# Start of the main loop: warm-up products removed from the tensor engine, the scalar engine's first supertile merged into the common supertile routine, and the vector engine's waits on the exponentiated row regrouped

A Trainium2 kernel in raw Bass, reviewed for correctness before it was run.

## The reference

~~~python
import numpy as np
import jax
import jax.numpy as jnp
def _softmax(x, axis=-1):
    return jax.nn.softmax(x, axis=axis)
def _gelu(x):
    return jax.nn.gelu(x, approximate=True)
def _silu(x):
    return jax.nn.silu(x)
def _sigmoid(x):
    return jax.nn.sigmoid(x)
def _layernorm(x, axis=-1, eps=1e-05):
    m = jnp.mean(x, axis=axis, keepdims=True)
    v = jnp.var(x, axis=axis, keepdims=True)
    return (x - m) / jnp.sqrt(v + eps)
def _scatter_add(tgt, idx, src, axis=0):
    return tgt.at[idx].add(src)
def _segment_sum(src, seg, n):
    return jax.ops.segment_sum(src, seg, n)
kernel_name = 'mk_adj_preln_d2_adj_r2_287347'
def setup_inputs(seed: int=0):
    np.random.seed(seed)
    _w = jnp.asarray
    def _rec_inputs():
        import jax
        import jax.numpy as jnp
        _gk = jax.random.key(seed)
        x = -0.0005207 + 1.001 * jax.random.normal(jax.random.fold_in(_gk, 1), (4096, 128), jnp.float32)
        _w = (1.0 + jnp.arange(4096, dtype=jnp.float32)) ** (-0.5)
        _w = _w / _w.mean()
        _pij = jnp.clip(0.000488281 * _w[:, None] * _w[None, :], 0.0, 1.0)
        _a = jax.random.uniform(jax.random.fold_in(_gk, 2), (4096, 4096)) < _pij
        _af = _a.astype(jnp.float32)
        adj = _af
        return (x, adj)
    x, adj = _rec_inputs()
    def _L0_gnn_setup():
        import jax, jax.numpy as jnp
        import numpy as np
        NEG_INF = -9000000000000000.0
        NEG_SLOPE = 0.2
        key = jax.random.key(seed)
        k1, k2, k3, k4 = jax.random.split(key, 4)
        N, d_in, d_out = (4096, 128, 128)
        x = jax.random.normal(k1, (N, d_in), dtype=jnp.float32)
        adj = jax.random.randint(k2, (N, N), 0, 2).astype(jnp.float32)
        W = jax.random.normal(k3, (d_in, d_out), dtype=jnp.float32) * (1.0 / np.sqrt(d_in))
        a = jax.random.normal(k4, (2 * d_out,), dtype=jnp.float32) * (1.0 / np.sqrt(2 * d_out))
        return {'x': x, 'adj': adj, 'W': W, 'a': a}
    _L0_gnn_all = _L0_gnn_setup()
    _L0_gnn_in = {k: v for k, v in _L0_gnn_all.items() if k in ('W', 'a')}
    del _L0_gnn_all
    def _L1_gnn_setup():
        import jax, jax.numpy as jnp
        import numpy as np
        N = 4096
        D = 128
        CUTOFF = 1.0
        MU = 1.0
        SIGMA = 0.5
        def sensitivity(r, mu, sigma):
            return jnp.exp(-(1.0 / r - 1.0 / mu) ** 2 / (2.0 * sigma * sigma))
        key = jax.random.key(seed)
        k_z, k_d, k_w = jax.random.split(key, 3)
        z = jax.random.normal(k_z, (N, D), dtype=jnp.float32)
        dist_matrix = jax.random.uniform(k_d, (N, N), dtype=jnp.float32) * 2.0 + 0.05
        W = jax.random.normal(k_w, (D, D), dtype=jnp.float32)
        B = jnp.zeros((D,), dtype=jnp.float32)
        return {'z': z, 'dist_matrix': dist_matrix, 'W': W, 'B': B}
    _L1_gnn_all = _L1_gnn_setup()
    _L1_gnn_in = {k: v for k, v in _L1_gnn_all.items() if k in ('W', 'B')}
    del _L1_gnn_all
    return {'x': x, 'adj': adj, 'L0_gnn_W': _L0_gnn_in['W'], 'L0_gnn_a': _L0_gnn_in['a'], 'L1_gnn_W': _L1_gnn_in['W'], 'L1_gnn_B': _L1_gnn_in['B']}
def reference(x, adj, L0_gnn_W, L0_gnn_a, L1_gnn_W, L1_gnn_B):
    import jax
    import jax.numpy as jnp
    def _L0_gnn_ref(x, adj, W, a):
        import jax, jax.numpy as jnp
        import numpy as np
        NEG_INF = -9000000000000000.0
        NEG_SLOPE = 0.2
        d_out = W.shape[1]
        Wh = x @ W
        e_src = Wh @ a[:d_out]
        e_dst = Wh @ a[d_out:]
        e = jax.nn.leaky_relu(e_src[:, None] + e_dst[None, :], NEG_SLOPE)
        N = Wh.shape[0]
        mask = (adj > 0) | jnp.eye(N, dtype=bool)
        e = jnp.where(mask, e, NEG_INF)
        alpha = jax.nn.softmax(e, axis=1)
        h = alpha @ Wh
        return h
    def _L1_gnn_ref(z, dist_matrix, W, B):
        import jax, jax.numpy as jnp
        import numpy as np
        N = 4096
        D = 128
        CUTOFF = 1.0
        MU = 1.0
        SIGMA = 0.5
        def sensitivity(r, mu, sigma):
            return jnp.exp(-(1.0 / r - 1.0 / mu) ** 2 / (2.0 * sigma * sigma))
        msg = z @ W + B
        sens = sensitivity(dist_matrix, MU, SIGMA)
        weights = jnp.where(dist_matrix < CUTOFF, sens, 0.0)
        return weights @ msg
    h = jnp.maximum(_layernorm(x, axis=-1), 0.0)
    x = x + _L0_gnn_ref(h, adj, L0_gnn_W, L0_gnn_a)
    h = jnp.maximum(_layernorm(x, axis=-1), 0.0)
    x = x + _L1_gnn_ref(h, adj, L1_gnn_W, L1_gnn_B)
    return x
_drawn_inputs = setup_inputs
def setup_inputs(seed=0):
    import zlib
    import numpy as np
    out = dict(_drawn_inputs(seed))
    spreads = {'L1_gnn_B': (0.0, 0.1)}
    factors = {}
    for name, (base, spread) in spreads.items():
        noise = np.random.default_rng([zlib.crc32(name.encode()), seed]).standard_normal(out[name].shape)
        drawn = base * np.exp(spread * noise) if base else spread * noise
        out[name] = jnp.asarray(drawn.astype(out[name].dtype))
    for name, factor in factors.items():
        out[name] = (out[name] * factor).astype(out[name].dtype)
    return out
~~~

## The kernel before

This version passed the check below.

Parts that the change does not touch are left out, as marked.

~~~python
import concourse.bass as bass
from concourse import mybir
from contextlib import ExitStack
REDUCE_MAX = bass.bass_isa.ReduceOp.max
N, D, P = 4096, 128, 128
NB = N // P
HR = 512
NH = N // HR
NS = NH // 2
KB = HR // P
CW = 1024
CPS = 2 * N // CW
AR = 4
GW = 4
GPC = CW // (GW * P)
GPS = N // (GW * P)
UPS = 2 * GPS
CR = 4
E1 = D + 1
E2 = D + 2
XO = 8
BPO = NB // XO
AQ = 4
BPQ = NB // AQ
WARM_BEFORE_SIGNS = 14
WARM_BEFORE_WEIGHTS = 12
MOMENTS_AHEAD = 3
TB = 4
WR = 2
MR = 2
POOL_STEPS = 12
G0_STEPS = 18
G1_STEPS = 6
RECIPROCAL_MAX = 1.0e18
TINY = 1.0e-30
EPS = 1e-5
SLOPE = 0.2
RANGE = 20.0
MASKED = -3.0e38
BELOW_ONE = 1.0 - 2.0 ** -24
def gnn_program(nc, x, adj, w0, a0, w1, b1, out):
    fp32, fp8, i32 = mybir.dt.float32, mybir.dt.float8e4, mybir.dt.int32
    ALU, ACT, AX = mybir.AluOpType, mybir.ActivationFunctionType, mybir.AxisListType
    adj_chunks = adj.rearrange("(s p k) (c n) -> s c p k n", k=KB, p=P, n=CW)
    adj_tiles = adj.rearrange("(s p k) n -> s k p n", p=P, k=KB)
    x_octants = x.rearrange("(o p k) d -> o p k d", p=P, k=KB)
    out_halves = out.rearrange("(s p k) d -> s p k d", k=KB, p=P)
    out_tiles = out.rearrange("(s p k) d -> s k p d", k=KB, p=P)
    adj_diagonal = [bass.AP(adj.tensor, adj.offset + k * (N + 1), [[KB * (N + 1), P], [HR * (N + 1), NH]])
                    for k in range(KB)]
    ctx = ExitStack()
    with ctx:
        def sb(name, shape, dt=fp32):
            return ctx.enter_context(nc.sbuf_tensor(name, shape, dt))
        def sem(name):
            return ctx.enter_context(nc.semaphore(name))
        ring = sb("adj_ring", [P, AR, KB * CW])
        x_sb = sb("x_sb", [P, NB, D])
        hT = sb("hT", [P, N])
        whe = sb("whe", [P, NB, E2])
        aw = sb("aw", [P, NB, E1])
        row = sb("row", [P, N])
        unmasked = sb("unmasked", [P, MR, GW, 2 * HR])
        weights = [hT[:, n * GW * HR:(n + 1) * GW * HR] for n in range(WR)]
        codes = sb("codes", [P, CR, KB * CW], fp8)
        summed = sb("summed", [P, 2, KB, E1])
        rden = sb("rden", [P, 2, KB])
        ident = sb("ident", [P, P])
        offdiag = sb("offdiag", [P, P])
        w0_sb = sb("w0_sb", [P, E2])
        w0T = sb("w0T", [P, D])
        a_sb = sb("a_sb", [P, 2])
        ones = sb("ones", [P, P])
        stats = sb("stats", [P, NB, 6])
        mv = sb("mv", [P, NB, 2])
# ... lines 76 to 88 left out
        neg_dmax = sb("neg_dmax", [P, 1])
        signs = sb("signs", [P, CPS])
        sizes = sb("sizes", [P, CPS])
        entries = sb("entries", [P, CPS // 2])
        excess = sb("excess", [P, 2, CPS // 2])
        excess_sum = sb("excess_sum", [P, CPS // 2])
        plain = sb("plain", [P, CPS // 2])
        plain_all = sb("plain_all", [P, 1])
        end_max = sb("end_max", [P, 1])
# ... lines 98 to 110 left out
        h2 = sb("h2", [P, D])
        h2T = sb("h2T", [P, D])
        code_words = codes[:, :, :].bitcast(fp32).rearrange("p c (k n) -> p c k n", k=KB)
        g_adj, g_score, g_weight, g_wT = (ring[:, n, :] for n in range(4))
        g_diag_d = unmasked[:, 0, 0, 0:KB * P]
        msg = aw[:, :, 0:D]
        def hn_block(b):
            return unmasked[:, b // 16, b % 16 // 4, b % 4 * P:(b % 4 + 1) * P]
        bank = [ctx.enter_context(nc.psum_tensor(f"bank{n}", [P, 512], fp32)) for n in range(8)]
        tr_bank = [bank[n][:, :].bitcast(fp8).rearrange("p (i e) -> p e i", e=GW) for n in range(TB)]
        def acc_of(h, k):
            return bank[4 + 2 * h + k // 2][:, (k % 2) * E1:(k % 2 + 1) * E1]
        w_loaded, a_loaded, diag_loaded = sem("w_loaded"), sem("a_loaded"), sem("diag_loaded")
        x_loaded = [sem(f"x_loaded{o}") for o in range(XO)]
        adj_ready = [sem(f"adj_ready{c}") for c in range(AR)]
        consts_set, ident_set = sem("consts_set"), sem("ident_set")
        w0T_done, w0T_copied, wa_done, wa_copied = (
            sem(n) for n in ("w0T_done", "w0T_copied", "wa_done", "wa_copied"))
        warmed, stats_set, moments_set, std_set, rstd_set, hn_done, hT_done, hT_copied = (
            sem(n) for n in ("warmed", "stats_set", "moments_set", "std_set", "rstd_set", "hn_done", "hT_done", "hT_copied"))
        whe_done, whe_copied, whe_last_copied, s_spread, s_row_low, s_row_high, row_set = (
            sem(n) for n in ("whe_done", "whe_copied", "whe_last_copied", "s_spread", "s_row_low", "s_row_high", "row_set"))
        ends_step, ends_reduced, dmax_set, a_set, q_set, aw_set, sd_set, pair_done, self_step = (
            sem(n) for n in ("ends_step", "ends_reduced", "dmax_set", "a_set", "q_set", "aw_set", "sd_set",
                             "pair_done", "self_step"))
        end_max_set = sem("end_max_set")
        transposed, unmasked_set, masked, mm_done, coded, summed_up = (
            sem(n) for n in ("transposed", "unmasked_set", "masked", "mm_done", "coded", "summed_up"))
        summed_set, rden_set, pool_step, finished, rows_free = (
            sem(n) for n in ("summed_set", "rden_set", "pool_step", "finished", "rows_free"))
        verdict_step, bad_reduced, flag_set = sem("verdict_step"), sem("bad_reduced"), sem("flag_set")
        g_w1, g_b1, g_loaded, g_diag, g_drow, g_drow_set = (
            sem(n) for n in ("g_w1", "g_b1", "g_loaded", "g_diag", "g_drow", "g_drow_set"))
        g0_vec, g0_exp, g0_tr, g0_ev, g0_mm, g0_std, g0_h2tr, g0_h2T, g0_msg = (
            sem(n) for n in ("g0_vec", "g0_exp", "g0_tr", "g0_ev", "g0_mm", "g0_std", "g0_h2tr",
                             "g0_h2T", "g0_msg"))
        g1_loaded, g1_vec, g1_act, g1_tr, g1_ev, g1_mm, g1_row_free = (
            sem(n) for n in ("g1_loaded", "g1_vec", "g1_act", "g1_tr", "g1_ev", "g1_mm", "g1_row_free"))
        block = ctx.enter_context(nc.Block())
        @block.sync
        def _(sp):
# ... lines 152 to 158 left out
            def load_into_used_slot(s, idx):
                sp.wait_ge(summed_up, s * CPS + idx - AR + 1)
                load_chunk(s, idx)
            sp.nop().then_inc(rows_free, 2 * 16)
# ... lines 163 to 173 left out
            for idx in range(1, AR):
                load_chunk(0, idx)
            for idx in range(AR, CPS):
                load_into_used_slot(0, idx)
            with sp.Fori(1, NS) as s:
                for idx in range(CPS):
                    load_into_used_slot(s, idx)
# ... lines 181 to 216 left out
        def _(pool):
            nc.gpsimd.memset(ident[:, :], 0.0).then_inc(consts_set, 1)
            nc.gpsimd.memset(offdiag[:, :], 1.0).then_inc(consts_set, 1)
            nc.gpsimd.memset(ones[:, :], 1.0).then_inc(consts_set, 1)
            nc.gpsimd.memset(eps_t[:, :], EPS).then_inc(consts_set, 1)
            nc.gpsimd.memset(below_one[:, :], BELOW_ONE).then_inc(consts_set, 1)
            nc.gpsimd.memset(minus_one[:, :], -1.0).then_inc(consts_set, 1)
            nc.gpsimd.memset(entries[:, :], float(KB * CW)).then_inc(consts_set, 1)
            nc.gpsimd.memset(excess_sum[:, :], 0.0).then_inc(consts_set, 1)
            pool.wait_ge(consts_set, 8)
# ... lines 227 to 237 left out
            def tally(s, part):
                done = part * (CPS // 2)
                chunks = slice(done, done + CPS // 2)
                pool.wait_ge(summed_up, s * CPS + done + CPS // 2)
                nc.gpsimd.tensor_tensor(excess[:, part, :], sizes[:, chunks], sizes[:, chunks],
                                        ALU.add).then_inc(pool_step, 1)
                pool.wait_ge(pool_step, s * POOL_STEPS + 4 * part + 1)
                pool.wait_ge(coded, s * CPS + done + CPS // 2)
                nc.gpsimd.tensor_tensor(excess[:, part, :], excess[:, part, :], signs[:, chunks],
                                        ALU.add).then_inc(pool_step, 1)
# ... lines 248 to 272 left out
            for part in range(2):
                pool.wait_ge(pool_step, (NS - 1) * POOL_STEPS + 8 + part)
                add_up(part)
            pool.wait_ge(verdict_step, 4)
            nc.gpsimd.partition_all_reduce(bad_all[:, :], bad[:, :], P,
                                           REDUCE_MAX).then_inc(bad_reduced, 1)
        @block.tensor
        def _(pe):
            pe.wait_ge(ident_set, 2)
            pe.wait_ge(w_loaded, 16)
            nc.tensor.transpose(bank[7][:, 0:D], w0_sb[:, 0:D], ident[:, :]).then_inc(w0T_done, 1)
            pe.wait_ge(w0T_copied, 1)
            pe.wait_ge(a_loaded, 16)
            nc.tensor.matmul(bank[6][:, 0:2], w0T[:, :], a_sb[:, :], start=True, stop=True).then_inc(wa_done, 1)
            def transpose_h(n):
                pe.wait_ge(hn_done, n + 1)
                if n >= 2:
                    pe.wait_ge(hT_copied, n - 1)
                for b in range(4):
                    last = nc.tensor.transpose(bank[n % 2][:, b * P:(b + 1) * P],
                                               hn_block(4 * n + b), ident[:, :])
                last.then_inc(hT_done, 1)
            def project(n):
                pe.wait_ge(hT_copied, n + 1)
                for half in range(2):
                    if n >= 1:
                        pe.wait_ge(whe_copied, 2 * n - 1 + half)
                    for b in range(2):
                        nb = 4 * n + 2 * half + b
                        last = nc.tensor.matmul(bank[2 + half][:, b * E2:(b + 1) * E2], hT[:, nb * P:(nb + 1) * P],
                                                w0_sb[:, :], start=(b == 0), stop=(b == 1), skip_group_check=True)
                    last.then_inc(whe_done, 1)
            def spread_s(n):
                if n + 1 < NB // 4:
                    pe.wait_ge(whe_copied, 2 * n + 2)
                else:
                    pe.wait_ge(whe_last_copied, 2)
                if n >= 4:
                    pe.wait_ge(s_row_low, n - 3)
                for b in range(4):
                    last = nc.tensor.transpose(bank[4 + n % 4][:, b * P:(b + 1) * P],
                                               whe[:, 4 * n + b, D:D + 1].broadcast_to([P, P]), ident[:, :])
                last.then_inc(s_spread, 1)
            transpose_h(0)
            pe.wait_ge(wa_copied, 1)
            for n in range(NB // 4):
                if n + 1 < NB // 4:
                    transpose_h(n + 1)
                if n >= 1 and n + 1 < NB // 4:
                    spread_s(n - 1)
                project(n)
            spread_s(NB // 4 - 2)
            spread_s(NB // 4 - 1)
            def keep_warm(products):
                for _ in range(products):
                    last = nc.tensor.matmul(bank[1][:, 0:P], ones[:, :], ident[:, :], start=True, stop=True)
                last.then_inc(warmed, 1)
            pe.wait_ge(hT_copied, NB // 4)
            keep_warm(WARM_BEFORE_SIGNS)
            pe.wait_ge(whe_last_copied, 2)
            pe.wait_ge(s_row_high, 4)
            def transpose_unit(s, u, first):
                idx, part = u // 4 * 2 + u % 2, u // 2 % 2
                if part == 0:
                    pe.wait_ge(coded, s * CPS + idx + 1)
                if not first or u >= TB:
                    pe.wait_ge(masked, s * UPS + u - TB + 1)
                for k in range(KB):
                    last = nc.tensor.transpose(bank[u % TB][:, k * P:(k + 1) * P],
                                               code_words[:, idx % CR, k, part * P:(part + 1) * P], ident[:, :])
                last.then_inc(transposed, 1)
            def multiply_unit(s, u, first, blocks=range(GW)):
                g, h = u // 2, u % 2
                if g == 0 and not first:
                    pe.wait_ge(summed_set, s * 2 - 1 + h)
                pe.wait_ge(masked, s * UPS + u + 1)
                for e in blocks:
                    jb = GW * g + e
                    if first and h == 0 and jb % BPQ == 0:
                        pe.wait_ge(aw_set, jb // BPQ + 1)
                    for k in range(KB):
                        last = nc.tensor.matmul(acc_of(h, k),
                                                weights[u % WR][:, e * HR + k * P:e * HR + (k + 1) * P],
                                                aw[:, jb, :], start=(jb == 0 and k % 2 == 0), stop=(jb == NB - 1),
                                                skip_group_check=True)
                if e == GW - 1:
                    last.then_inc(mm_done, 1)
            def supertile(s, first, last):
                for u in range(1 if first else 0, UPS):
                    if u + 2 < UPS:
                        transpose_unit(s, u + 2, first)
                    elif not last:
                        transpose_unit(s + 1, u + 2 - UPS, False)
                    multiply_unit(s, u, first)
            transpose_unit(0, 0, True)
            keep_warm(WARM_BEFORE_WEIGHTS)
            pe.wait_ge(warmed, 2)
            multiply_unit(0, 0, True, range(1))
            transpose_unit(0, 1, True)
            multiply_unit(0, 0, True, range(1, GW))
            transpose_unit(0, 2, True)
            supertile(0, True, False)
            with pe.Fori(1, NS - 1) as s:
                supertile(s, False, False)
            supertile(NS - 1, False, True)
            def general_transposes(tr, ev, t):
                for n in range(8):
                    if n >= 4:
                        pe.wait_ge(ev, t * 8 + n - 3)
                    for b in range(4):
                        jb = 4 * n + b
                        last = nc.tensor.transpose(bank[n % 4][:, b * P:(b + 1) * P],
                                                   g_weight[:, jb * P:(jb + 1) * P], ident[:, :])
                    last.then_inc(tr, 1)
            pe.wait_ge(flag_set, 1)
            general = pe.value_load(flag[0:1, 0:1])
            with pe.If(general != 0):
                for n in range(8):
                    pe.wait_ge(g_diag, n + 1)
                    if n >= 2:
                        pe.wait_ge(g_drow_set, n - 1)
                    nc.tensor.matmul(bank[n % 2][:, :], ones[:, :], g_diag_d, start=True, stop=True).then_inc(g_drow, 1)
                pe.wait_ge(g_drow_set, 8)
                pe.wait_ge(g_w1, 16)
                with pe.Fori(0, NB) as t:
# ... lines 398 to 400 left out
                    for jb in range(NB):
                        last = nc.tensor.matmul(bank[4][:, 0:D], g_wT[:, jb * P:(jb + 1) * P], whe[:, jb, 0:D],
                                                start=(jb == 0), stop=(jb == NB - 1))
                    last.then_inc(g0_mm, 1)
                    pe.wait_ge(g0_vec, G0_STEPS * t + G0_STEPS - 1)
                    nc.tensor.transpose(bank[5][:, 0:P], h2[:, :], ident[:, :]).then_inc(g0_h2tr, 1)
                    pe.wait_ge(g0_h2T, t + 1)
                    nc.tensor.matmul(bank[6][:, 0:D], h2T[:, :], w1_sb[:, :],
                                     start=True, stop=True).then_inc(g0_msg, 1)
                pe.wait_ge(g0_vec, G0_STEPS * NB)
                with pe.Fori(0, NB) as t:
# ... lines 412 to 414 left out
                    for jb in range(NB):
                        last = nc.tensor.matmul(bank[4][:, 0:D], g_wT[:, jb * P:(jb + 1) * P], msg[:, jb, :],
                                                start=(jb == 0), stop=(jb == NB - 1))
                    last.then_inc(g1_mm, 1)
        @block.scalar
        def _(act):
            act.wait_ge(consts_set, 8)
            def deviations(o):
                octant = slice(o * BPO, (o + 1) * BPO)
                act.wait_ge(moments_set, o + 1)
                nc.scalar.activation(std[:, octant], mv[:, octant, 1], ACT.Sqrt,
                                     bias=eps_t[:, :]).then_inc(std_set, 1)
            def rectify(n):
                act.wait_ge(hT_done, n + 1)
                nc.scalar.activation(hT[:, n * 512:(n + 1) * 512], bank[n % 2][:, :],
                                     ACT.Relu).then_inc(hT_copied, 1)
            def s_row(n):
                act.wait_ge(s_spread, n + 1)
                nc.scalar.activation(row[:, n * 512:(n + 1) * 512], bank[4 + n][:, :],
                                     ACT.Copy).then_inc(s_row_low, 1)
            def q_of_blocks(blocks):
                nc.scalar.activation(q_col[:, blocks], whe[:, blocks, D + 1], ACT.Exp,
                                     scale=-(1 - SLOPE)).then_inc(q_set, 1)
            def r_row(nodes):
                nc.scalar.activation(row[:, nodes], row[:, nodes], ACT.Exp, scale=-(1 - SLOPE)).then_inc(row_set, 1)
            def await_chunk(s, idx, first):
                act.wait_ge(adj_ready[idx % AR], (s * 2 + idx // AR + 1) * 16)
                if not first or idx >= CR:
                    act.wait_ge(transposed, s * UPS + idx // 2 * 4 + idx % 2 - 5)
                if idx == 0 and not first:
                    act.wait_ge(pool_step, s * POOL_STEPS - POOL_STEPS + 2)
                if idx == CPS // 2 and not first:
                    act.wait_ge(pool_step, s * POOL_STEPS - POOL_STEPS + 6)
            def code_entries(idx):
                nc.scalar.activation(codes[:, idx % CR], ring[:, idx % AR, :], ACT.Sign, bias=below_one[:, :], scale=-1.0,
                                     accum_out=signs[:, idx:idx + 1], saturate=False).then_inc(coded, 1)
            def sum_entries(idx):
                nc.scalar.activation(ring[:, idx % AR, :], ring[:, idx % AR, :], ACT.Abs,
                                     accum_out=sizes[:, idx:idx + 1]).then_inc(summed_up, 1)
            def supertile(s, last):
                for idx in range(CPS):
                    if idx + 2 < CPS:
                        await_chunk(s, idx + 2, False)
                    elif not last:
                        await_chunk(s + 1, idx + 2 - CPS, False)
                    sum_entries(idx)
                    if idx + 2 < CPS or not last:
                        code_entries((idx + 2) % CPS)
            def first_supertile():
                code_next(2)
                sum_entries(0)
                code_next(3)
                sum_entries(1)
                sum_entries(2)
                code_next(4)
                code_next(5)
                sum_entries(3)
                act.wait_ge(s_row_low, 4)
                act.wait_ge(s_row_high, 4)
                for idx in range(4, CPS):
                    sum_entries(idx)
                    code_next(idx + 2)
                    if idx >= CPS - NS + 1:
                        ahead = idx - CPS + NS
                        r_row(slice(ahead * 2 * HR, (ahead + 1) * 2 * HR))
            def code_next(idx):
                await_chunk(idx // CPS, idx % CPS, idx < CPS)
                code_entries(idx % CPS)
            def copy_projection(n):
                for half in range(2):
                    act.wait_ge(whe_done, 2 * n + half + 1)
                    nb = 4 * n + 2 * half
                    nc.scalar.activation(whe[:, nb:nb + 2, :],
                                         bank[2 + half][:, 0:2 * E2].rearrange("p (b n) -> p b n", b=2),
                                         ACT.Copy).then_inc(whe_copied, 1)
            for o in range(MOMENTS_AHEAD):
                deviations(o)
            rectify(0)
            for n in range(NB // 4 - 1):
                if n + MOMENTS_AHEAD < XO:
                    deviations(n + MOMENTS_AHEAD)
                rectify(n + 1)
                if 1 <= n <= 4:
                    s_row(n - 1)
                copy_projection(n)
            act.wait_ge(s_row_low, 2)
            r_row(slice(0, 2 * HR))
            q_of_blocks(slice(0, BPQ))
            act.wait_ge(whe_copied, NB // 2 - 2)
            act.wait_ge(whe_last_copied, 2)
            q_of_blocks(slice(BPQ, NB))
            code_next(0)
            act.wait_ge(dmax_set, 1)
            nc.scalar.activation(aw[:, :, D], whe[:, :, D + 1], ACT.Exp, bias=neg_dmax[:, :]).then_inc(a_set, 1)
            code_next(1)
            act.wait_ge(sd_set, 1)
            nc.scalar.activation(pair_ii[:, :], sd_sum[:, :], ACT.Exp, scale=-(1 - SLOPE)).then_inc(pair_done, 1)
            first_supertile()
            with act.Fori(1, NS - 1) as s:
                supertile(s, False)
            supertile(NS - 1, True)
            def general_copies(tr, ev, t):
                for n in range(8):
                    act.wait_ge(tr, t * 8 + n + 1)
                    nc.scalar.activation(g_wT[:, n * 512:(n + 1) * 512], bank[n % 4][:, :],
                                         ACT.Copy).then_inc(ev, 1)
            act.wait_ge(flag_set, 1)
            general = act.value_load(flag[0:1, 0:1])
            with act.If(general != 0):
                for n in range(8):
                    act.wait_ge(g_drow, n + 1)
                    nc.scalar.activation(row[:, n * 512:(n + 1) * 512], bank[n % 2][:, :],
                                         ACT.Copy).then_inc(g_drow_set, 1)
                with act.Fori(0, NB) as t:
                    act.wait_ge(g0_vec, G0_STEPS * t + 10)
                    nc.scalar.activation(g_weight, g_score, ACT.Exp, bias=neg_top[:, :],
                                         accum_out=den[:, :]).then_inc(g0_exp, 1)
                    general_copies(g0_tr, g0_ev, t)
                    act.wait_ge(g0_vec, G0_STEPS * t + 15)
                    nc.scalar.activation(std[:, 0:1], mv[:, 0, 1:2], ACT.Sqrt,
                                         bias=eps_t[:, :]).then_inc(g0_std, 1)
                    act.wait_ge(g0_h2tr, t + 1)
                    nc.scalar.activation(h2T[:, :], bank[5][:, 0:P], ACT.Relu).then_inc(g0_h2T, 1)
                with act.Fori(0, NB) as t:
                    act.wait_ge(g1_vec, G1_STEPS * t + 4)
                    nc.scalar.activation(g_weight, g_score, ACT.Square, bias=minus_one[:, :]).then_inc(g1_act, 1)
                    act.wait_ge(g1_act, t * 2 + 1)
                    nc.scalar.activation(g_score, g_weight, ACT.Exp, scale=-2.0).then_inc(g1_act, 1)
                    general_copies(g1_tr, g1_ev, t)
        @block.vector
        def _(dve):
            dve.wait_ge(consts_set, 8)
            dve.wait_ge(w0T_done, 1)
            nc.vector.tensor_copy(w0T[:, :], bank[7][:, 0:D]).then_inc(w0T_copied, 1)
            def moments(o):
                blocks = range(o * BPO, (o + 1) * BPO)
                dve.wait_ge(x_loaded[o], 16)
                for b in blocks:
                    last = nc.vector.bn_stats(stats[:, b, :], x_sb[:, b, :])
                last.then_inc(stats_set, 1)
                dve.wait_ge(stats_set, o + 1)
                for b in blocks:
                    last = nc.vector.bn_aggr(mv[:, b, :], stats[:, b, :])
                last.then_inc(moments_set, 1)
            def normalise(o):
                octant = slice(o * BPO, (o + 1) * BPO)
                dve.wait_ge(std_set, o + 1)
                nc.vector.reciprocal(rstd[:, octant], std[:, octant]).then_inc(rstd_set, 1)
                dve.wait_ge(rstd_set, o + 1)
                for b in range(o * BPO, (o + 1) * BPO):
                    last = nc.vector.tensor_scalar(hn_block(b), x_sb[:, b, :], mv[:, b, 0:1], rstd[:, b:b + 1],
                                                   ALU.subtract, ALU.mult)
                last.then_inc(hn_done, 1)
            moments(0)
            dve.wait_ge(wa_done, 1)
            nc.vector.tensor_copy(w0_sb[:, D:D + 2], bank[6][:, 0:2]).then_inc(wa_copied, 1)
            for o in range(1, MOMENTS_AHEAD):
                moments(o)
# ... lines 573 to 584 left out
            def unmask_columns(s, g, e):
                jb = GW * g + e
                return nc.vector.tensor_scalar(unmasked[:, g % MR, e, :], row[:, bass.ds(s * (2 * HR), 2 * HR)],
                                               q_col[:, jb:jb + 1], 1.0, ALU.mult, ALU.max)
            def await_unmasked_slot(s, g, first):
# ... lines 590 to 596 left out
            def mask_unit(u):
                g, h = u // 2, u % 2
                nc.vector.scalar_tensor_tensor(weights[u % WR].rearrange("p (e i) -> p e i", e=GW), tr_bank[u % TB],
                                               0.0, unmasked[:, g % MR, :, h * HR:(h + 1) * HR],
                                               ALU.is_lt, ALU.mult).then_inc(masked, 1)
            def finish_half(s, h, first):
# ... lines 603 to 613 left out
            def judge():
                def verdict(ins, n):
                    ins.then_inc(verdict_step, 1)
                    dve.wait_ge(verdict_step, n)
                dve.wait_ge(pool_step, (NS - 1) * POOL_STEPS + 10)
                verdict(nc.vector.tensor_scalar(plain[:, :], excess_sum[:, :], 0.0, None, ALU.is_equal), 1)
                verdict(nc.vector.tensor_reduce(plain_all[:, :], plain[:, :], AX.X, ALU.min), 2)
                dve.wait_ge(end_max_set, 1)
                verdict(nc.vector.tensor_scalar(good[:, :], end_max[:, :], RANGE, plain_all[:, :],
                                                ALU.is_le, ALU.mult), 3)
                verdict(nc.vector.tensor_scalar(bad[:, :], good[:, :], -1.0, 1.0, ALU.mult, ALU.add), 4)
                dve.wait_ge(bad_reduced, 1)
                nc.vector.tensor_copy(flag[:, :], bad_all[:, :]).then_inc(flag_set, 1)
            def supertile(s, first, last):
                for u in range(UPS):
                    g, h = u // 2, u % 2
                    if g + 1 < GPS or not last:
                        ahead = (s, g + 1) if g + 1 < GPS else (s + 1, 0)
                        if h == 0:
                            await_unmasked_slot(*ahead, first and g + 1 < GPS)
                            if first and g + 1 == GPS:
                                dve.wait_ge(row_set, 2)
                        if first and u == 0:
                            await_unit(s, u, first)
                            mask_unit(u)
                            unmask_columns(*ahead, 0)
                            unmask_columns(*ahead, 1)
                        elif first:
                            unmask_columns(*ahead, 2 * h)
                            quarter = unmask_columns(*ahead, 2 * h + 1)
                            if h == 1:
                                quarter.then_inc(unmasked_set, 1)
                            await_unit(s, u, first)
                            mask_unit(u)
                            if u == 2:
                                self_edges()
                        elif u == 1:
                            await_unit(s, u, first)
                            unmask_columns(*ahead, 2)
                            mask_unit(u)
                            finish_half(s - 1, 1, first=False)
                            unmask_columns(*ahead, 3).then_inc(unmasked_set, 1)
                        else:
                            unmask_columns(*ahead, 2 * h)
                            await_unit(s, u, first)
                            quarter = unmask_columns(*ahead, 2 * h + 1)
                            if h == 1:
                                quarter.then_inc(unmasked_set, 1)
                            mask_unit(u)
                            if u == 0:
                                finish_half(s - 1, 0, first=False)
                    else:
                        await_unit(s, u, first)
                        mask_unit(u)
                if last:
                    judge()
                    for h in range(2):
                        finish_half(s, h, first=False)
                        dve.wait_ge(rden_set, s * 2 + h + 1)
                        for k in range(KB):
# ... lines 674 to 678 left out
            def s_row(n):
                dve.wait_ge(s_spread, n + 1)
                nc.vector.tensor_copy(row[:, n * 512:(n + 1) * 512], bank[n][:, :]).then_inc(s_row_high, 1)
            s_row(4)
            s_row(5)
            for half in range(2):
                dve.wait_ge(whe_done, NB // 2 - 1 + half)
                nb = NB - 4 + 2 * half
                nc.vector.tensor_copy(whe[:, nb:nb + 2, :],
                                      bank[2 + half][:, 0:2 * E2].rearrange("p (b n) -> p b n", b=2)).then_inc(whe_last_copied, 1)
            s_row(6)
            dve.wait_ge(q_set, 1)
            dve.wait_ge(row_set, 1)
            dve.wait_ge(hT_done, NB // 4)
            unmask_columns(0, 0, 0)
            dve.wait_ge(whe_copied, NB // 2 - 2)
            dve.wait_ge(whe_last_copied, 2)
            for n, (col, op, neg) in enumerate(((D + 1, ALU.max, False), (D + 1, ALU.min, True),
                                                (D, ALU.max, False), (D, ALU.min, True))):
                nc.vector.tensor_reduce(ends[:, n:n + 1], whe[:, :, col], AX.X, op, negate=neg).then_inc(ends_step, 1)
            nc.vector.tensor_tensor(sd_sum[:, :], whe[:, :, D], whe[:, :, D + 1], ALU.add).then_inc(sd_set, 1)
            s_row(7)
            unmask_columns(0, 0, 1)
            dve.wait_ge(ends_reduced, 1)
            nc.vector.tensor_scalar(neg_dmax[:, :], ends_all[:, 0:1], -1.0, None, ALU.mult).then_inc(dmax_set, 1)
            nc.vector.tensor_reduce(end_max[:, :], ends_all[:, :], AX.X, ALU.max).then_inc(end_max_set, 1)
            unmask_columns(0, 0, 2)
            unmask_columns(0, 0, 3).then_inc(unmasked_set, 1)
            dve.wait_ge(q_set, 2)
            supertile(0, True, False)
            dve.wait_ge(row_set, NS)
            with dve.Fori(1, NS - 1) as s:
                supertile(s, False, False)
            supertile(NS - 1, False, True)
            dve.wait_ge(flag_set, 1)
            general = dve.value_load(flag[0:1, 0:1])
            with dve.If(general != 0):
                for n in range(8):
                    if n >= 1:
                        dve.wait_ge(g_drow, n)
                    nc.vector.tensor_tensor(g_diag_d.rearrange("p (k i) -> p k i", k=KB),
                                            ident[:, :].rearrange("p (o i) -> p o i", o=1).broadcast_to([P, KB, P]),
                                            whe[:, KB * n:KB * (n + 1), D + 1:E2].broadcast_to([P, KB, P]),
                                            ALU.mult).then_inc(g_diag, 1)
                dve.wait_ge(g_drow_set, 8)
                dve.wait_ge(g_b1, 16)
                with dve.Fori(0, NB) as t:
                    def step(ins, n):
                        ins.then_inc(g0_vec, 1)
# ... lines 728 to 745 left out
                    dve.wait_ge(g0_mm, t + 1)
                    step(nc.vector.scalar_tensor_tensor(x1_tile[:, :], bank[4][:, 0:D], rden[:, 0, 0:1],
                                                        x_sb[:, bass.ds(t, 1), :], ALU.mult, ALU.add), 12)
                    step(nc.vector.bn_stats(stats[:, 0, :], x1_tile[:, :]), 13)
# ... lines 750 to 780 left out
_INS = ["x", "adj", "L0_gnn_W", "L0_gnn_a", "L1_gnn_W", "L1_gnn_B"]
def kernel(**inputs):
# ... lines 783 to 787 left out
    for name in _INS:
        a = np.ascontiguousarray(inputs[name])
        arrays[f"in_{name}"] = a
        args.append(nc.dram_tensor(f"in_{name}", a.shape, mybir.dt.from_np(a.dtype), kind="ExternalInput").ap())
    args.append(nc.dram_tensor("out_0", (N, D), mybir.dt.float32, kind="ExternalOutput").ap())
# ... lines 793 to 795 left out
~~~

## The change

The change simplifies how the first supertile starts. The tensor engine no longer runs dummy products into bank 1, and their semaphore goes with them. The scalar engine runs one `supertile(s, first, last)` for every supertile: chunks 0 to 2 are coded ahead, and the three remaining row exponentials follow the sums of chunks 4 to 6. The vector engine waits once for all `NS` row pieces, before the first use of a piece beyond supertile 0.

~~~diff
--- before.py
+++ after.py
@@ -11,9 +11,8 @@
 CW = 1024
 CPS = 2 * N // CW
 AR = 4
 GW = 4
-GPC = CW // (GW * P)
 GPS = N // (GW * P)
 UPS = 2 * GPS
 CR = 4
 E1 = D + 1
@@ -21,10 +20,8 @@
 XO = 8
 BPO = NB // XO
 AQ = 4
 BPQ = NB // AQ
-WARM_BEFORE_SIGNS = 14
-WARM_BEFORE_WEIGHTS = 12
 MOMENTS_AHEAD = 3
 TB = 4
 WR = 2
 MR = 2
@@ -125,10 +122,10 @@
         adj_ready = [sem(f"adj_ready{c}") for c in range(AR)]
         consts_set, ident_set = sem("consts_set"), sem("ident_set")
         w0T_done, w0T_copied, wa_done, wa_copied = (
             sem(n) for n in ("w0T_done", "w0T_copied", "wa_done", "wa_copied"))
-        warmed, stats_set, moments_set, std_set, rstd_set, hn_done, hT_done, hT_copied = (
-            sem(n) for n in ("warmed", "stats_set", "moments_set", "std_set", "rstd_set", "hn_done", "hT_done", "hT_copied"))
+        stats_set, moments_set, std_set, rstd_set, hn_done, hT_done, hT_copied = (
+            sem(n) for n in ("stats_set", "moments_set", "std_set", "rstd_set", "hn_done", "hT_done", "hT_copied"))
         whe_done, whe_copied, whe_last_copied, s_spread, s_row_low, s_row_high, row_set = (
             sem(n) for n in ("whe_done", "whe_copied", "whe_last_copied", "s_spread", "s_row_low", "s_row_high", "row_set"))
         ends_step, ends_reduced, dmax_set, a_set, q_set, aw_set, sd_set, pair_done, self_step = (
             sem(n) for n in ("ends_step", "ends_reduced", "dmax_set", "a_set", "q_set", "aw_set", "sd_set",
@@ -322,14 +319,9 @@
                     spread_s(n - 1)
                 project(n)
             spread_s(NB // 4 - 2)
             spread_s(NB // 4 - 1)
-            def keep_warm(products):
-                for _ in range(products):
-                    last = nc.tensor.matmul(bank[1][:, 0:P], ones[:, :], ident[:, :], start=True, stop=True)
-                last.then_inc(warmed, 1)
             pe.wait_ge(hT_copied, NB // 4)
-            keep_warm(WARM_BEFORE_SIGNS)
             pe.wait_ge(whe_last_copied, 2)
             pe.wait_ge(s_row_high, 4)
             def transpose_unit(s, u, first):
                 idx, part = u // 4 * 2 + u % 2, u // 2 % 2
@@ -364,10 +356,8 @@
                     elif not last:
                         transpose_unit(s + 1, u + 2 - UPS, False)
                     multiply_unit(s, u, first)
             transpose_unit(0, 0, True)
-            keep_warm(WARM_BEFORE_WEIGHTS)
-            pe.wait_ge(warmed, 2)
             multiply_unit(0, 0, True, range(1))
             transpose_unit(0, 1, True)
             multiply_unit(0, 0, True, range(1, GW))
             transpose_unit(0, 2, True)
@@ -450,37 +440,28 @@
                                      accum_out=signs[:, idx:idx + 1], saturate=False).then_inc(coded, 1)
             def sum_entries(idx):
                 nc.scalar.activation(ring[:, idx % AR, :], ring[:, idx % AR, :], ACT.Abs,
                                      accum_out=sizes[:, idx:idx + 1]).then_inc(summed_up, 1)
-            def supertile(s, last):
+            def supertile(s, first, last):
                 for idx in range(CPS):
+                    if first and idx < 2:
+                        sum_entries(idx)
+                        if idx == 0:
+                            await_chunk(0, 3, True)
+                            code_entries(3)
+                        continue
                     if idx + 2 < CPS:
-                        await_chunk(s, idx + 2, False)
+                        await_chunk(s, idx + 2, first)
                     elif not last:
                         await_chunk(s + 1, idx + 2 - CPS, False)
                     sum_entries(idx)
                     if idx + 2 < CPS or not last:
                         code_entries((idx + 2) % CPS)
-            def first_supertile():
-                code_next(2)
-                sum_entries(0)
-                code_next(3)
-                sum_entries(1)
-                sum_entries(2)
-                code_next(4)
-                code_next(5)
-                sum_entries(3)
-                act.wait_ge(s_row_low, 4)
-                act.wait_ge(s_row_high, 4)
-                for idx in range(4, CPS):
-                    sum_entries(idx)
-                    code_next(idx + 2)
-                    if idx >= CPS - NS + 1:
-                        ahead = idx - CPS + NS
-                        r_row(slice(ahead * 2 * HR, (ahead + 1) * 2 * HR))
-            def code_next(idx):
-                await_chunk(idx // CPS, idx % CPS, idx < CPS)
-                code_entries(idx % CPS)
+                    if first and 4 <= idx < 4 + NS - 1:
+                        if idx == 4:
+                            act.wait_ge(s_row_low, 4)
+                            act.wait_ge(s_row_high, 4)
+                        r_row(slice((idx - 3) * 2 * HR, (idx - 2) * 2 * HR))
             def copy_projection(n):
                 for half in range(2):
                     act.wait_ge(whe_done, 2 * n + half + 1)
                     nb = 4 * n + 2 * half
@@ -502,18 +483,22 @@
             q_of_blocks(slice(0, BPQ))
             act.wait_ge(whe_copied, NB // 2 - 2)
             act.wait_ge(whe_last_copied, 2)
             q_of_blocks(slice(BPQ, NB))
-            code_next(0)
+            await_chunk(0, 0, True)
+            code_entries(0)
             act.wait_ge(dmax_set, 1)
             nc.scalar.activation(aw[:, :, D], whe[:, :, D + 1], ACT.Exp, bias=neg_dmax[:, :]).then_inc(a_set, 1)
-            code_next(1)
+            await_chunk(0, 1, True)
+            code_entries(1)
             act.wait_ge(sd_set, 1)
             nc.scalar.activation(pair_ii[:, :], sd_sum[:, :], ACT.Exp, scale=-(1 - SLOPE)).then_inc(pair_done, 1)
-            first_supertile()
+            await_chunk(0, 2, True)
+            code_entries(2)
+            supertile(0, True, False)
             with act.Fori(1, NS - 1) as s:
-                supertile(s, False)
-            supertile(NS - 1, True)
+                supertile(s, False, False)
+            supertile(NS - 1, False, True)
             def general_copies(tr, ev, t):
                 for n in range(8):
                     act.wait_ge(tr, t * 8 + n + 1)
                     nc.scalar.activation(g_wT[:, n * 512:(n + 1) * 512], bank[n % 4][:, :],
@@ -631,9 +616,9 @@
                         ahead = (s, g + 1) if g + 1 < GPS else (s + 1, 0)
                         if h == 0:
                             await_unmasked_slot(*ahead, first and g + 1 < GPS)
                             if first and g + 1 == GPS:
-                                dve.wait_ge(row_set, 2)
+                                dve.wait_ge(row_set, NS)
                         if first and u == 0:
                             await_unit(s, u, first)
                             mask_unit(u)
                             unmask_columns(*ahead, 0)
@@ -705,9 +690,8 @@
             unmask_columns(0, 0, 2)
             unmask_columns(0, 0, 3).then_inc(unmasked_set, 1)
             dve.wait_ge(q_set, 2)
             supertile(0, True, False)
-            dve.wait_ge(row_set, NS)
             with dve.Fori(1, NS - 1) as s:
                 supertile(s, False, False)
             supertile(NS - 1, False, True)
             dve.wait_ge(flag_set, 1)
~~~

## The check

The check is the build for the chip, then a run in the instruction-level simulator with its race detector on. The run must end, and the outputs must be finite and agree with the reference within bounds. The ways it can end:

A. it passes
B. a data race: two accesses to the same memory (SBUF, PSUM or DRAM) that nothing orders, a PSUM bank conflict among them
C. a semaphore race: a wait that different increments can meet, or an increment or clear that is not ordered with a wait and can change what the wait sees
D. deadlock or hang: instructions wait on each other for ever, whether the build finds the cycle, the simulator stops, or the run times out
E. NaN or inf turns up in an output or on the way
F. wrong values: finite, but they differ from the reference by more than the check allows
G. a read of memory that was never written or still holds another tile's data, or an access out of bounds
H. the build refuses the kernel: no space, an operand or instruction that the hardware rules do not allow, or a check of the builder such as low-precision accumulation
I. the chip stops the program with an error

## The review, before the run

Constants: CPS=8, UPS=16, AR=CR=TB=4, NS=4, GPS=8, POOL_STEPS=12.

**Scalar order against the ring and the codes.** The new first supertile issues code 0, 1, 2, then sum 0, code 3, sum 1. From there it alternates sum 2, code 4, sum 3, code 5, up to sum 7 and code (1,1). `coded` and `summed_up` still count chunks in order, so every threshold keeps its meaning. Each chunk is coded before its in-place Abs. The loop from s=1 starts with (1,0) and (1,1) already coded, as before.

Code slot reuse: chunk 4 waits for `transposed` 3, and chunk 0 feeds units 0 and 2. Chunk 5 waits for 4 (units 1 and 3). Chunk (1,0) waits for 16-5=11 (units 8 and 10). All are sufficient.

**Deadlock through the moved waits.** `await_chunk` now precedes the sum of the current chunk, where the old order had sum 2 and sums 4 to 7 first.
- Before sum 2: chunk 4 needs `summed_up` 1, already posted. `transposed` 3 needs `coded` 2, `masked` 1 and the first `aw` quarter; the code that sets `a_set` is already past.
- Before sum 3: chunk 5 needs `summed_up` 2. Unit 3 has no code or mask wait in the first supertile.
- Before sum 4: chunk 6 needs `summed_up` 3, and `transposed` 7 needs `masked` 3.
- Before sum 6: chunk (1,0) needs `summed_up` 8-4+1=5, met by sum 4. `pool_step` 2 needs `summed_up` 4 and `coded` 4.

No wait depends on the sum behind it.

**`row_set`.** One increment comes before the supertile. `4 <= idx < 4 + NS - 1` gives idx 4, 5, 6 and slices 1, 2, 3, so the total is 4 = NS. The `s_row_low` and `s_row_high` waits precede the first of these.

**Vector wait, the least trusted place.** `dve.wait_ge(row_set, NS)` now sits at u=14, before `mask_unit(14)`, when `masked` is 14. The fourth increment comes at scalar idx 6 and needs `transposed` 11. Unit 10 needs `masked` 7, `coded` 6 and the multiplies up to unit 7, which use two `aw` quarters. The Pool tally it needs waits on the scalar engine's first four sums and codes. Nothing in the visible code needs `masked` 15, so there is no cycle. The wait also stands ahead of every read of row pieces 1 to 3, so the deleted wait before `Fori` is redundant. Before it, supertile 0 reads only columns 0 to 1023, which are disjoint from the later in-place Exp.

**Tensor engine and PSUM.** `warmed` was waited on only by the tensor engine in visible code. Bank 1's last earlier reader is `rectify(7)`, still covered by `pe.wait_ge(hT_copied, NB // 4)`. Banks 2 and 3 are covered by the `whe_copied` waits in `project` and by `whe_last_copied` 2. Banks 4 to 7 are covered by the `s_row_low` waits in `spread_s` and `s_row_high` 4. `multiply_unit(0, 0, ...)` still waits for `masked` 1. Transposes fill all 512 columns of their bank, so no unwritten words are read. The accumulator start flags are untouched. By the Trainium skill's "TensorE: Matmul & The Clock Gate", idle time before the products costs clock rate, not values.

**Tally buffers.** `signs` and `sizes` of supertile 1 are overwritten only after `pool_step` 2 for chunk 0 and 6 for chunk 4. Both waits are kept, since `await_chunk(s + 1, ..., False)`, for chunk 0, and the loop's `supertile(s, False, False)`, for chunk 4, both pass `first` as False.

**Build.** The semaphore tuple has seven names on each side. `first_supertile` and `code_next` have no caller left in the fully shown scalar block. A hidden use of `GPC` or `warmed` would break the build, but nothing visible suggests one.

**Numerics.** The same operations act on the same operands.

A 94%, B 1.5%, C 0.5%, D 2%, E 0.3%, F 0.7%, G 0.3%, H 0.6%, I 0.1%.

Forecast: A.

## The result

The version passed the check.

## Why

The version passed, so the question is what holds each place that moved.

**The scalar engine's look-ahead.** `await_chunk` for chunk idx+2 now always stands before `sum_entries(idx)`. The load it depends on is released by `sp.wait_ge(summed_up, s * CPS + idx - AR + 1)`. With AR=4, chunk idx+2 needs idx-1 sums, and idx sums have been issued by then, so there is one sum of slack. With a look-ahead of four, chunk idx+4 would need idx+1 sums, the last of which stands behind the wait. Scalar and sync would then wait on each other for ever.

**Code slots.** The reuse wait is `s * UPS + idx // 2 * 4 + idx % 2 - 5` on `transposed`. Chunk 4 takes the slot of chunk 0, read by units 0 and 2, and waits for 3. Chunk 5 waits for 4, which covers units 1 and 3. Chunk (1,0) waits for 11, which covers units 8 and 10. One less in any of these would let a Sign overwrite codes that a transpose may still be reading.

**The row pieces.** One `r_row` runs before the supertile. `4 <= idx < 4 + NS - 1` adds idx 4, 5 and 6, so `row_set` reaches 4, exactly what `dve.wait_ge(row_set, NS)` asks. A bound one lower would leave the count at 3 and hang the vector engine. A bound one higher would give columns 4096 to 5119 of a 4096-column `row`.

**The moved vector wait.** It stands at u=14, after 14 masked units. The fourth `row_set` comes after the scalar engine's await for chunk (1,0), which needs `transposed` 11, `summed_up` 5 and `pool_step` 2. On the tensor engine, unit 10 is transposed after `multiply_unit(0, 7, ...)`, which needs `masked` 8. Eight is below 14, so the visible code has no cycle. Had the last `r_row` stood behind an await for 18 transposes, there would be one: the eighteenth follows the multiply of unit 14, which needs `masked` 15.

The same wait replaces the one deleted before `Fori`. It precedes the vector engine's first visible read of any piece beyond piece 0, and before it the visible `unmask_columns` calls read columns 0 to 1023 alone, which the later in-place exponentials do not touch.

**The removed products.** They wrote bank 1 and signalled `warmed`, which visible code awaited only on the tensor engine. The next writer of bank 1 is the transpose of unit 1. Its last earlier reader, `rectify(7)`, is covered by `pe.wait_ge(hT_copied, NB // 4)`, which stays. `weights` shares memory with `hT`. The vector engine overwrites it in `mask_unit`, which in its own program order follows `dve.wait_ge(whe_done, NB // 2 - 1 + half)`, hence the last `project`. The transposes of units 2 and 3 write banks 2 and 3 after `pe.wait_ge(whe_last_copied, 2)`, which stays; `spread_s(NB // 4 - 1)` already waits for the same count.

**Tally columns.** Chunks 0 and 4 of supertile 1 still wait for `pool_step` 2 and 6, because the call across the boundary, for chunk 0, and the loop's `supertile(s, False, False)`, for chunk 4, both pass `first` as False.

**Not settled.** The bodies of `await_unit`, `await_unmasked_slot`, `finish_half` and parts of the Pool block are left out. No printed output shows whether `flag` sent the run into the general branch. A run with any of these waits removed is not run.

## On a chip

The pass says nothing about speed: the Trainium skill's "TensorE: Matmul & The Clock Gate" puts an idle array at half clock, so without the dummy products the first real products may run slower on a chip, with the same values. By the code, the new wait at u=14 may also stall the vector engine for a time that no run shown measures.

## The review in hindsight

The forecast was right. The step that decided it was treating `dve.wait_ge(row_set, NS)` as the place of least trust. The review placed it at 14 masked units and followed the fourth increment back to `transposed` 11 and "the multiplies up to unit 7". That closes the cycle question for the visible code with numbers. Counting idx 4, 5 and 6 against NS closed another way to hang.

One step was too loose. "`transposed` 7 needs `masked` 3" reads only unit 6's own wait. In the first supertile the tensor engine transposes unit 6 at u=4, after `multiply_unit(0, 3, ...)`, so program order raises the need to `masked` 4. The conclusion survives, since the only codes that units 0 to 3 need are those of chunks 0 and 1, already issued. With less slack, counting only the explicit wait could have hidden a deadlock. The review did count program order correctly for unit 10.

The review did not raise that `weights` shares memory with `hT`. The vector engine's own waits on `whe_done`, which the change keeps, order its overwriting after the last `project`.

## What to carry to other kernels

When a special first trip is folded into a common loop, recount the look-ahead against the slots: here a wait for chunk idx+2 ahead of the release of chunk idx does not depend on that release, because four slots leave one release of slack.

When a wait moves earlier or its threshold rises, find the increment that meets it and list everything that increment needs. Include what program order on each engine forces, beyond the explicit waits.

When instructions and their semaphore are deleted, check that the remaining waits still cover the last reader of every buffer or bank written next.
